# A change to a kernel

A Trainium2 kernel in raw Bass. Each change is traced through the code before it is run; then its result is given, and at the end why.

## The inputs

From the reference program:

~~~python
kernel_name = 'mk_flamingo_gated_d2_seqx_r8_9b3e4b'
~~~

The reference program's inputs, by name, type and shape:

~~~text
x: float32 [16, 128, 256]
ctx_2048: float32 [16, 128, 256]
mask_BxS2_if1: int32 [16, 128]
g_xattn: float32 [2]
g_ffn: float32 [2]
L0_xattn_ln_w: float32 [256]
L0_xattn_ln_b: float32 [256]
L0_xattn_wq: float32 [2048, 256]
L0_xattn_wq_scale: float32 []
L0_xattn_q_in_scale: float32 [256]
L0_xattn_wqx: float32 [2048, 256]
L0_xattn_wqx_scale: float32 []
L0_xattn_qx_in_scale: float32 [256]
L0_xattn_wk: float32 [1024, 256]
L0_xattn_wk_scale: float32 []
L0_xattn_k_in_scale: float32 [256]
L0_xattn_wv: float32 [1024, 256]
L0_xattn_wv_scale: float32 []
L0_xattn_v_in_scale: float32 [256]
L0_xattn_w_kv_x: float32 [2048, 256]
L0_xattn_qln_w: float32 [128]
L0_xattn_qln_b: float32 [128]
L0_xattn_kln_w: float32 [128]
L0_xattn_kln_b: float32 [128]
L0_xattn_qxln_w: float32 [128]
L0_xattn_qxln_b: float32 [128]
L0_xattn_kxln_w: float32 [128]
L0_xattn_kxln_b: float32 [128]
L0_xattn_wproj: float32 [256, 4096]
L0_xattn_proj_w_scale: float32 []
L0_xattn_proj_in_scale: float32 []
L0_xattn_proj_smooth: float32 [4096]
L0_ffn_gate_w: float32 [704, 256]
L0_ffn_up_w: float32 [704, 256]
L0_ffn_down_w: float32 [256, 704]
L0_ffn_gate_s: float32 [704]
L0_ffn_up_s: float32 [704]
L0_ffn_down_s: float32 [256]
L1_xattn_w_q: float32 [256, 256]
L1_xattn_w_k: float32 [64, 256]
L1_xattn_w_v: float32 [64, 256]
L1_xattn_w_o: float32 [256, 256]
L1_xattn_b_o: float32 [256]
L1_ffn_w_gate: float32 [256, 8]
L1_ffn_w1: float32 [8, 256, 1024]
L1_ffn_w2: float32 [8, 1024, 256]
~~~

## The kernel

This version passes the check below. Parts that the changes do not touch are left out, as marked.

~~~python
from contextlib import ExitStack
import numpy as np
import concourse.bass as bass
from concourse import mybir
F32 = mybir.dt.float32
FR = mybir.dt.float32r
BF16 = mybir.dt.bfloat16
I32 = mybir.dt.int32
U32 = mybir.dt.uint32
U16 = mybir.dt.uint16
ALU = mybir.AluOpType
ACT = mybir.ActivationFunctionType
AX = mybir.AxisListType.X
# ... lines 14 to 19 left out
N = G * NB
# ... lines 21 to 35 left out
def small_columns():
    at, n = {}, 0
    for name in SMALL:
        at[name] = n
        n += WIDTH.get(name, 1)
# ... lines 41 to 49 left out
def build(nc, x, xctxT, maskT, maskrow, small, wqT, wqxT, wkT, wvT, wkvT, smooth, wprojT, gateT, upT, downT, downs,
# ... lines 51 to 53 left out
    with ctx:
# ... lines 55 to 65 left out
        B1 = psum("B1", [128, 512])
        B2 = psum("B2", [128, 512])
        SS = psum("SS", [128, 512])
# ... lines 69 to 74 left out
        X = sb("X", [128, NB, H])
# ... lines 76 to 174 left out
        mx = [sb(f"mx{i}", [128, 4], BF16) for i in range(2)]
# ... lines 176 to 195 left out
        s_proja, s_proj, s_sqa, s_sqb, s_vev, s_red, s_rstd, s_mul, s_mulk, s_Tq, s_T, s_evk = (
            sem(n) for n in ("proja", "proj", "sqa", "sqb", "vev", "red", "rstd", "mul", "mulk", "Tq", "T", "evk"))
        s_S, s_mx, s_ST, s_ex, s_LO, s_y0, s_ys, s_rb, s_T2, s_rt, s_C, s_add = (
            sem(n) for n in ("S", "mx", "ST", "ex", "LO", "y0", "ys", "rb", "T2", "rt", "C", "add"))
# ... lines 200 to 277 left out
            sp.wait_ge(s_vq, i - 1)
            sp.wait_ge(s_vs[b % 2], stored(g // 2, b))
            sp.dma_start(V[i % 7][:, 1, 0:128], v_d[g, S * b:S * b + S, :]).then_inc(s_ld[i % 2], 16)
        def sp_store_keys(sp, i):
            g, b = divmod(i, NB)
            sp.wait_ge(s_evk, i + 1)
            sp.dma_start(kt_d[g // 2, :, S * b:S * b + S], KT[i % 2][:, 256:384]).then_inc(s_kst[i % 2], 16)
        def sp_load_keys(sp, i):
            g, b = divmod(i, NB)
            sp.wait_ge(s_ST, i - 1)
            sp.wait_ge(s_kst[b % 2], stored(g // 2, b))
            sp.dma_start(KT[i % 2][:, 0:128], kt_d[g // 2, :, S * b:S * b + S]).then_inc(s_mr[i % 2], 16)
        def sp_proj_weights(sp, g):
            sp.wait_ge(s_wl, 2 * g + 2)
            for part in range(2):
                r0 = 2048 * part + 256 * g
                sp.dma_start(WR[:, 512 * part:512 * part + 512].rearrange("p (c n) -> p c n", c=2),
                             wprojT[r0:r0 + 256, :].rearrange("(c p) n -> p c n", p=128)).then_inc(s_w, 16)
        def sp_smooth(sp, g):
            if g == 0:
                sp.wait_ge(s_sr, 32)
            if g > 1:
                sp.wait_ge(s_vq, 16 * (g - 2) + 16)
            for part in range(2):
                r0 = 2048 * part + 256 * g
                sp.dma_start(RSM[g % 2][:, :, 1 - part, :],
                             rsm_d[0:1, r0:r0 + 256].rearrange("a (j d) -> a j d", j=2).broadcast_to([128, 2, 128])).then_inc(
                                 s_rsm[g % 2], 16)
        def sp_context(sp, i):
            q4, c = divmod(i, 2)
            if i:
                sp.wait_ge(s_ctx, i)
            sp.dma_start(CR[:], xc[:, c, 512 * q4:512 * q4 + 512]).then_inc(s_c, 16)
        def sp_attention_0(sp):
            xv = x.rearrange("b p h -> p b h")
            sp.dma_start(X[:, 0:4, :], xv[:, 0:4, :]).then_inc(s_x[0], 16)
            sp_context(sp, 0)
            sp_weights(sp, 0, 0)
            sp_weights(sp, 0, 1)
            sp.wait_ge(s_srv, 1)
            sp.dma_start(rsm_d.rearrange("a (c d) -> (a c) d", d=256), SRR).then_inc(s_sr, 16)
            sp_values_smooth(sp, 0)
            sp_smooth(sp, 0)
            for i in range(1, 4):
                sp.dma_start(X[:, 4 * i:4 * i + 4, :], xv[:, 4 * i:4 * i + 4, :]).then_inc(s_x[i], 16)
            sp_context(sp, 1)
            sp_proj_weights(sp, 0)
            for n in range(N + 9):
                if n % 4 == 0 and n <= 12:
                    sp_store_tokens(sp, n // 4)
                if 0 <= n - 4 < N and (n - 4) // NB % 2 == 0:
                    sp_store_keys(sp, n - 4)
                if NB <= n - 3 < N and (n - 3) // NB % 2:
                    sp_load_keys(sp, n - 3)
                if 0 <= n - 1 < N and (n <= NB or set_of((n - 1) // NB) == "v"):
                    sp_store_values(sp, n - 1)
                if NB <= n < N:
                    sp_load_values(sp, n)
                for q4 in range(4):
                    if n == 12 + 4 * (q4 > 1) or n > 16 and (n - 4 * q4 - 4) % NB == 0:
                        g = 1 if n <= 16 else (n - 4 * q4 - 4) // NB + 1
                        if set_of(g):
                            sp_load_tokens(sp, g, q4)
                for at_, g in weight_steps(n):
                    if at_ == W_LOAD0:
                        sp_weights(sp, g, 0)
                        sp_smooth(sp, g)
                        if set_of(g) == "v":
                            sp_values_smooth(sp, g)
                    if at_ == W_LOAD1:
                        sp_weights(sp, g, 1)
                    if at_ == W_LOADP:
                        sp_proj_weights(sp, g)
                if n < 12 and n % 4 < 2:
                    sp_context(sp, 2 * (n // 4 + 1) + n % 4)
        def pe_quad_turn(pe, q4):
            pe.wait_ge(s_zv, q4 + 1)
            if q4 == 0:
                pe.wait_ge(s_ident, 1)
            if q4 in (1, 2):
# ... lines 358 to 363 stand in the diff
                for j in range(4):
                    i = pe.transpose(bank[:, 128 * j:128 * j + 128], z_of(4 * q4 + j)[:, 128 * c:128 * c + 128], identf[:])
                i.then_inc(s_qturn, 1)
        def pe_first_values(pe, i):
            q4, b = divmod(i, 4)
            if b == 0:
                pe.wait_ge(s_q, 8 * q4 + 8)
            if i == 0:
                pe.wait_ge(s_lnt, 4)
            if i >= 4:
                pe.wait_ge(s_evk, i - 3)
            xv_ = XK[2 * (q4 % 2) + 1][:].bitcast(F32)
            for c in range(2):
                t = pe.matmul(B2[:, 256:512], xv_[:, c, S * b:S * b + S], WV0[:, c, :], start=c == 0, stop=c == 1)
            t.then_inc(s_v0, 1)
        def pe_proj(pe, i):
            g, b = divmod(i, NB)
            wh, wl = WH[g % 2], WL[g % 2]
            bs = slice(S * b, S * b + S)
            q4, j = divmod(b, 4)
            if b == 0:
                pe.wait_ge(s_wl, 2 * g + 2)
            if g == 0 and j == 0:
                pe.wait_ge(s_q, 8 * q4 + 4)
            if i:
                pe.wait_ge(s_sqa, i)
            for k in range(2):
                for c in range(2):
                    pe.matmul(PA[:, 256 * k:256 * k + 256], XQ[:, k, c, bs], wh[:, c, 256 * k:256 * k + 256],
                              start=c == 0, stop=False)
                    t = pe.matmul(PA[:, 256 * k:256 * k + 256], XQ[:, k, c, bs], wl[:, c, 256 * k:256 * k + 256],
                                  start=False, stop=c == 1)
            t.then_inc(s_proja, 1)
            if i:
                pe.wait_ge(s_vev, i)
            if g == 0 and j:
                pe_first_values(pe, i)
            if g == 0 and j == 0:
                pe.wait_ge(s_ctx, 2 * q4 + 2)
            for c in range(2):
                pe.matmul(PA[:, 512:768], CH[:, c, bs], wh[:, c, 512:768], start=c == 0, stop=False)
                pe.matmul(PA[:, 512:768], CH[:, c, bs], wl[:, c, 512:768], start=False, stop=False)
                t = pe.matmul(PA[:, 512:768], CL[:, c, bs], wh[:, c, 512:768], start=False, stop=c == 1)
            if i == 0:
                pe.wait_ge(s_identb, 2)
                pe_quad_turn(pe, 1)
            if set_of(g):
                if g == 0 and j == 0:
                    pe.wait_ge(s_q, 8 * q4 + 6)
                if g and j == 0:
                    pe.wait_ge(s_ct[q4], 16 * g)
                xk = XK[q4 if g else 2 * (q4 % 2)]
                for c in range(2):
                    pe.matmul(PA[:, 768:1024], xk[:, c, S * j:S * j + S], wh[:, c, 768:1024], start=c == 0, stop=False)
                    t = pe.matmul(PA[:, 768:1024], xk[:, c, S * j:S * j + S], wl[:, c, 768:1024], start=False, stop=c == 1)
            t.then_inc(s_proj, 1)
            if g == 0 and j == 0:
# ... lines 421 to 426 stand in the diff
                if h == 4:
                    pe.wait_ge(s_mulk, i + 1)
                    if i + 4 <= NB:
                        pe.wait_ge(s_vb, i + 4)
                o = 128 * (0, 0, 0, 0, 1, 0, 2)[h]
                dst = B1[:, 128 * h:128 * h + 128] if h < 4 else B2[:, o:o + 128]
                t = pe.transpose(dst, QN[i % 4][:, 128 * h:128 * h + 128], identf[:])
                if h == 3:
                    t.then_inc(s_Tq, 1)
# ... lines 436 to 454 stand in the diff
            for h in range(4):
                t = pe.matmul(SS[:, 128 * h:128 * h + 128], m[:, h:h + 1].broadcast_to([128, 128]), negib[:],
                              start=False, stop=h == 3)
            t.then_inc(s_ST, 1)
        def pe_weigh(pe, i):
            p, v = PP[i % 2], (V[i % 7], VR1[i % 4])
            pe.wait_ge(s_vq, i + 1)
            if i == N - 1:
                pe.wait_ge(s_ex, N)
            if i:
                pe.wait_ge(s_y0, i)
            for h in range(4):
                z, j = divmod(h, 2)
                t = pe.matmul(PO[:, z, 129 * j:129 * j + 129], p[:, 128 * h:128 * h + 128], v[j][:, 1 - z, :], start=True, stop=True)
            t.then_inc(s_LO, 1)
        def pe_turn(pe, i):
            pe.wait_ge(s_rb, i + 1)
            if i:
                pe.wait_ge(s_add, i)
            for h in range(4):
                t = pe.transpose(PT[:, 128 * h:128 * h + 128], RB[i % 2][:, 128 * h:128 * h + 128], identb[:])
            t.then_inc(s_T2, 1)
        def pe_outproj(pe, i):
            g = i // NB
            pe.wait_ge(s_rt, i + 1)
            if i % NB == 0:
                pe.wait_ge(s_pl, g + 1)
            for n, w in enumerate((PH[g % 2], PLo[g % 2])):
                for h in range(4):
                    t = pe.matmul(PC[:, 0:256], RT[:, 128 * h:128 * h + 128], w[:, h, :], start=n == 0 and h == 0,
                                  stop=n == 1 and h == 3)
            t.then_inc(s_C, 1)
        def pe_turn_z(pe, q4):
# ... lines 488 to 493 stand in the diff
                for j in range(4):
                    t = pe.transpose(bank[:, 128 * j:128 * j + 128], z_of(4 * q4 + j)[:, 128 * c:128 * c + 128], identf[:])
                t.then_inc(s_tz, 1)
# ... lines 497 to 514 stand in the diff
                    pe_quad_turn(pe, 2 if n == 3 else 3)
                if N + 5 <= n < N + 8:
                    pe_turn_z(pe, n - N - 5)
        def act_quad_turned(a, q4):
            for c, bank in ((0, B1), (1, B2)):
                a.wait_ge(s_qturn, 2 * q4 + c + 1)
                if q4 and c == 0:
                    a.wait_ge(s_qm, 8 * q4)
                a.activation(LNT[:, c], bank[:], ACT.Identity, bias=col("ln_b", c), scale=col("ln_w", c)).then_inc(s_lnt, 1)
        def act_quad_scale(a, q4, n):
            k, c = divmod(n, 2)
            i = 8 * q4 + n
            a.wait_ge(s_lnt, 2 * q4 + c + 1)
            if i == 0:
                a.wait_ge(s_sc, 1)
            if i >= 3:
                a.wait_ge(s_qs, i - 2)
            a.activation(QY[i % 3][:], LNT[:, c], ACT.Copy, scale=scn[:, k, c:c + 1])
            if i >= 2:
                a.wait_ge(s_qs, i - 1)
            a.activation(QM[i % 2][:], LNT[:, c], ACT.Abs, scale=scq[:, k, c:c + 1]).then_inc(s_qm, 1)
        def act_context(a, i):
            q4, c = divmod(i, 2)
            a.wait_ge(s_c, 16 * (i + 1))
            a.activation(CH[:, c, 512 * q4:512 * q4 + 512], CR[:], ACT.Copy).then_inc(s_ch, 1)
        def act_weights_scale(a, c):
            raw = raws(0)[c]
            a.wait_ge(*ready_w(0, c))
            for s0, s1, k in ((0, 256, 0), (256, 512, 1), (768, 1024, 2)):
                a.activation(raw[:, s0:s1], raw[:, s0:s1], ACT.Copy, scale=csc[:, k, c:c + 1])
            a.activation(WV0[:, c], WV0[:, c], ACT.Copy, scale=csc[:, 3, c:c + 1]).then_inc(s_wsc, 1)
        def act_weights_upper(a, g, c):
            a.wait_ge(s_wcen, 2 * g + c + 1)
            if g > 1 and c == 0:
                a.wait_ge(s_proj, 16 * (g - 2) + 16)
            n = width(g)
            a.activation(WH[g % 2][:, c, 0:n], raws(g)[c][:, 0:n], ACT.Copy).then_inc(s_wh, 1)
        def act_weights_proj(a, g):
            a.wait_ge(*ready_p(g))
            if g == 1:
                a.wait_ge(s_q, 32)
            if g > 1:
                a.wait_ge(s_C, 16 * (g - 2) + 16)
            a.activation(PH[g % 2][:].rearrange("p c n -> p (c n)"), WR[:], ACT.Copy).then_inc(s_ph, 1)
        def act_evac(a, i):
            a.wait_ge(s_Tq, i + 1)
            for n, o in (("q", 0), ("qx", 256)):
                a.activation(QT[i % 2][:, o:o + 256], B1[:, o:o + 256], ACT.Identity, bias=col(n + "b"), scale=col(n + "w"))
            g, b = divmod(i, NB)
            a.wait_ge(s_T, i + 1)
            t = a.activation(KT[i % 2][:, 128:256], B2[:, 128:256], ACT.Identity, bias=col("kxb"), scale=col("kxw"))
            if g % 2 == 0:
                if i >= 2:
                    a.wait_ge(s_kst[i % 2], stored(g // 2, b - 2))
                t = a.activation(KT[i % 2][:].rearrange("p (n t) -> p n t", t=128)[:, ::2, :],
                                 B2[:, 0:384].rearrange("p (n t) -> p n t", t=128)[:, ::2, :], ACT.Identity, bias=col("kb"),
                                 scale=col("kw"))
            t.then_inc(s_evk, 1)
        def act_scale_keys(a, i):
            j, h = divmod(i, 2)
            if h == 0:
                a.wait_ge(s_rstd, j + 1)
            for k in range(4, heads(i // NB)):
                q = QN[i % 4][:, 128 * k:128 * k + 128]
                t = a.activation(q, q, ACT.Copy, scale=yy[j % 2][:, h, k:k + 1])
            t.then_inc(s_mulk, 1)
        def act_expo(a, i):
            a.wait_ge(s_ST, i + 1)
            a.activation(PP[i % 2], SS[:], ACT.Exp, scale=SC0).then_inc(s_ex, 1)
        def act_turned(a, i):
            a.wait_ge(s_T2, i + 1)
            a.activation(RT[:], PT, ACT.Copy).then_inc(s_rt, 1)
        def act_copy_square(a, i):
            q = QN[i % 4]
            a.wait_ge(s_proja, i + 1)
            a.activation(q[:, 0:512], PA[:, 0:512], ACT.Copy)
            if i:
                a.wait_ge(s_red, i)
            a.activation(SQ[:, 0:512], PA[:, 0:512], ACT.Square).then_inc(s_sqa, 1)
            g, b = divmod(i, NB)
# ... lines 595 to 608 left out
        def act_turn_z(a, q4):
            for c, bank in ((0, B1), (1, B2)):
                a.wait_ge(s_tz, 2 * q4 + c + 1)
                a.activation(XF[:, c, 512 * q4:512 * q4 + 512], bank[:], ACT.Copy).then_inc(s_xf, 1)
        def act_attention_0(a):
            a.dma_start(sm[:], small).then_inc(s_small, 16)
            a.dma_start(SR, smooth.rearrange("a (c d) -> (a c) d", d=256)).then_inc(s_sr, 16)
            a.wait_ge(s_small, 16)
            a.activation(th[:], sm[:, AT["gx0"]:AT["gx0"] + 4], ACT.Tanh).then_inc(s_th, 1)
            act_context(a, 0)
            a.wait_ge(s_sc, 1)
            act_weights_scale(a, 0)
            act_weights_scale(a, 1)
            act_quad_turned(a, 0)
            for k in range(8):
                act_quad_scale(a, 0, k)
                if k == 3:
                    act_weights_upper(a, 0, 0)
                    act_weights_upper(a, 0, 1)
                    act_context(a, 1)
            act_quad_turned(a, 1)
            for n in range(N + 9):
                if quad_at(n):
                    q4, k = quad_at(n)
                    act_quad_scale(a, q4, k)
                    act_quad_scale(a, q4, k + 1)
                if 0 <= n - 4 < N:
                    act_evac(a, n - 4)
                if 0 <= n - 5 < N:
                    act_expo(a, n - 5)
                if 0 <= n - 7 < N:
                    act_turned(a, n - 7)
                if 0 <= n - 3 < N:
                    act_scale_keys(a, n - 3)
                if n < N:
                    act_copy_square(a, n)
                if n == 1:
                    act_weights_proj(a, 0)
                for at_, g in weight_steps(n):
                    if at_ == W_SPLIT0 or at_ == W_SPLIT1:
                        act_weights_upper(a, g, at_ == W_SPLIT1)
                    if at_ == W_PROJ:
                        act_weights_proj(a, g)
                if n < 12 and 1 <= n % 4 <= 2:
                    act_context(a, 2 * (n // 4 + 1) + n % 4 - 1)
                if n in (3, 7):
                    act_quad_turned(a, 2 if n == 3 else 3)
                if n in (N + 6, N + 7):
                    act_parts(a, n - N - 6)
                if N + 5 <= n < N + 8:
                    act_turn_z(a, n - N - 5)
                if n == N + 4:
                    act_gate_up_parts(a)
        def dve_quad_round(v, q4, n):
            i = 8 * q4 + n
            y, m, s_ = QY[i % 3], QM[i % 2], QS[i % 2]
            v.wait_ge(s_qm, i + 1)
            if i >= 2:
                v.wait_ge(s_q, i - 1)
            v.scalar_tensor_tensor(out=s_[:], in0=m[:], scalar=QMIN, in1=y[:], op0=ALU.max, op1=ALU.add).then_inc(*vs.up())
            v.wait_ge(*vs.at())
            v.scalar_tensor_tensor(out=s_[:], in0=m[:], scalar=QMIN, in1=s_[:], op0=ALU.max, op1=ALU.subtract).then_inc(s_qs, 1)
        def dve_variances(v, q4):
            v.wait_ge(s_x[q4], 16)
            moments(v, xr, quads[q4])
            r = slice(4 * q4, 4 * q4 + 4)
            v.tensor_scalar(rt[:, 0, r], mv[:, r, 1], 1.0 + EPS, EPS * EPS, ALU.mult, ALU.add).then_inc(s_lguess, 1)
        def dve_normalised(v, q4):
            v.wait_ge(s_lroot, q4 + 1)
            scaled(v, xr, z_of, quads[q4], s_zv)
        def dve_weights_centre(v, g, c):
            i = 2 * g + c
            v.wait_ge(s_wsc, i + 1)
            if i >= 2:
                v.wait_ge(s_wcen, i - 1)
            for h, n in ((0, 4), (5, heads(g) - 4)):
                w_ = raws(g)[c][:, 128 * h:128 * h + 128 * n].rearrange("p (h d) -> p h d", d=128)
                m = wm[:, c, min(h, 4):min(h, 4) + n]
                v.tensor_reduce(m, w_, AX, ALU.add).then_inc(*vs.up())
                v.wait_ge(*vs.at())
                v.tensor_scalar(m, m, 1.0 / 128, None, ALU.mult).then_inc(s_wmean, 1)
        def dve_weights_lower(v, c):
            v.wait_ge(s_wh, c + 1)
# ... lines 692 to 698 stand in the diff
            v.scalar_tensor_tensor(out=X[:, b, :], in0=PC[:, 0:256], scalar=cx[:, 0:1], in1=X[:, b, :], op0=ALU.mult,
                                   op1=ALU.add).then_inc(s_add, 1)
        def dve_reduce(v, i):
            j, h = divmod(i, 2)
            n = heads(i // NB)
            v.wait_ge(s_sqb, i + 1)
            v.tensor_reduce(vv[j % 2][:, h, 0:n], SQ[:, 0:128 * n].rearrange("p (h d) -> p h d", d=128), AX,
                            ALU.add).then_inc(s_red, 1)
        def dve_mul(v, i):
            j, h = divmod(i, 2)
            y, q = yy[j % 2], QN[i % 4][:].rearrange("p (h d) -> p h d", d=128)
            if h == 0:
                v.wait_ge(s_rstd, j + 1)
            v.tensor_tensor(q[:, 0:4], q[:, 0:4], y[:, h, 0:4].unsqueeze(2).broadcast_to([128, 4, 128]),
                            ALU.mult).then_inc(s_mul, 1)
        def dve_values_scaled(v, i):
            v.wait_ge(s_vev, i + 1)
            if i >= NB:
                v.wait_ge(s_ld[i % 2], 16 * ((i - NB) // 2 + 1))
# ... lines 718 to 724 stand in the diff
            v.wait_ge(*vs.at())
# ... lines 726 to 731 stand in the diff
            if i:
                v.wait_ge(s_rb, i)
            v.tensor_scalar(M[:].bitcast(U16), Y[:].bitcast(U16), 0x7FFF, None, ALU.bitwise_and).then_inc(*vs.up())
            v.wait_ge(*vs.at())
            v.tensor_scalar(M[:], M[:], QMIN, None, ALU.max).then_inc(*vs.up())
            v.wait_ge(*vs.at())
            v.scalar_tensor_tensor(out=YS[:], in0=Y[:], scalar=1.0 / TWO20, in1=M[:], op0=ALU.mult, op1=ALU.add).then_inc(s_ys, 1)
        def dve_attention_0(v):
            v.wait_ge(s_ident, 1)
            v.tensor_copy(identb[:], identf[:]).then_inc(s_identb, 1)
            v.tensor_scalar(negib[:], identf[:], -1.0, None, ALU.mult).then_inc(s_identb, 1)
            v.wait_ge(s_small, 16)
            v.tensor_tensor(cx[:], col("pws"), col("pis"), ALU.mult).then_inc(*vs.up())
            v.wait_ge(*vs.at())
            v.wait_ge(s_th, 1)
            v.tensor_tensor(cx[:], cx[:], th[:, 0:1], ALU.mult).then_inc(s_cx, 1)
            for k in range(4):
                v.reciprocal(scq[:, k, :], sm[:, AT[kinds[k]]:AT[kinds[k]] + 2]).then_inc(*vs.up())
            v.wait_ge(*vs.at())
            for k in range(4):
                v.tensor_scalar(scn[:, k, :], scq[:, k, :], -1.0, None, ALU.mult).then_inc(*vs.up())
                v.tensor_scalar(csc[:, k, :], sm[:, AT[kinds[k]]:AT[kinds[k]] + 2], col(scales[k]), None, ALU.mult)
            v.wait_ge(*vs.at())
            v.tensor_scalar(scq[:], scq[:], TWO20, None, ALU.mult).then_inc(s_sc, 1)
            v.wait_ge(s_sr, 16)
            v.reciprocal(SRR, SR).then_inc(*vs.up())
            v.wait_ge(*vs.at())
            v.tensor_tensor(SRR[:, 128:256], SRR[:, 128:256], SR[:, 0:128], ALU.mult).then_inc(s_srv, 1)
            dve_variances(v, 0)
            dve_normalised(v, 0)
            dve_weights_centre(v, 0, 0)
            dve_weights_centre(v, 0, 1)
            for k in range(8):
                dve_quad_round(v, 0, k)
                if k == 3:
                    dve_weights_lower(v, 0)
                    dve_weights_lower(v, 1)
                    dve_variances(v, 1)
                if k == 5:
                    dve_normalised(v, 1)
# ... lines 772 to 779 stand in the diff
                    dve_reduce(v, n - 1)
                if 0 <= n - 3 < N:
                    dve_mul(v, n - 3)
                if quad_at(n):
# ... lines 784 to 789 stand in the diff
                    dve_values_scaled(v, n - 2)
                for at_, g in weight_steps(n):
                    if at_ == W_CENTRE0 or at_ == W_CENTRE1:
                        dve_weights_centre(v, g, at_ == W_CENTRE1)
                if n in (0, 2):
                    dve_normalised(v, 2 + n // 2)
                if n == N + 5:
                    dve_gate_parts(v)
                for q4 in range(3):
                    last = N - NB + 4 * q4 + 3
                    if n == last + 8:
                        v.wait_ge(s_add, last + 1)
                        root_input(v, range(4 * q4, 4 * q4 + 4))
                    if n == last + 9:
                        v.wait_ge(s_lroot, q4 + 5)
                        scaled(v, xr, z_of, range(4 * q4, 4 * q4 + 4), s_lnorm)
        def pool_quad_round(p, q4, n):
            k, c = divmod(n, 2)
            i = 8 * q4 + n
            ts = slice(512 * q4, 512 * q4 + 512)
            dst = XQ[:, k, c, ts] if k < 2 else XK[2 * (q4 % 2) + k - 2][:, c, :]
            if q4 >= 2 and n == 4:
                p.wait_ge(s_proj, 4 * q4 - 4)
                p.wait_ge(s_xs[q4 % 2], 32)
            p.wait_ge(s_qs, i + 1)
            if n == 0:
                p.wait_ge(s_lnt, 2 * q4 + 2)
            p.tensor_scalar(dst, QS[i % 2][:], 448.0, -448.0, ALU.min, ALU.max).then_inc(s_q, 1)
        def pool_context(p, i):
            q4, c = divmod(i, 2)
            ts = slice(512 * q4, 512 * q4 + 512)
            p.wait_ge(s_ch, i + 1)
            p.tensor_tensor(CL[:, c, ts], CR[:], CH[:, c, ts], ALU.subtract).then_inc(s_ctx, 1)
        def pool_weights_scale(p, g, c):
            raw = raws(g)[c]
            p.wait_ge(*ready_w(g, c))
            scaled_ = [(0, 256, 0), (256, 512, 1)]
            if set_of(g):
                scaled_.append((768, 1024, 2 if set_of(g) == "k" else 3))
            for s0, s1, k in scaled_:
                t = p.tensor_scalar(raw[:, s0:s1], raw[:, s0:s1], csc[:, k, c:c + 1], None, ALU.mult)
            t.then_inc(s_wsc, 1)
        def pool_first_weights_centre(p, c):
            raw = raws(0)[c]
            p.wait_ge(s_wsc, c + 1)
            for n_, (h, n) in enumerate(((0, 4), (5, 3))):
                w_ = raw[:, 128 * h:128 * h + 128 * n].rearrange("p (h d) -> p h d", d=128)
                m = wm[:, c, min(h, 4):min(h, 4) + n]
                p.wait_ge(s_wmean, 2 * c + n_ + 1)
                t = p.tensor_tensor(w_, w_, m.unsqueeze(2).broadcast_to([128, n, 128]), ALU.subtract)
            t.then_inc(*ps.up())
        def pool_first_weights_smooth(p, c):
            raw = raws(0)[c]
            if c == 0:
                p.wait_ge(*ps.at())
                p.wait_ge(s_rsm[0], 32)
                p.wait_ge(s_rsv, 16)
            w_ = WV0[:, c].rearrange("p (g d) -> p g d", g=2)
            p.tensor_tensor(w_, w_, RSV[:], ALU.mult)
            p.tensor_tensor(raw[:, 512:640], raw[:, 512:640], RSM[0][:, 0, 0], ALU.mult).then_inc(s_wcen, 1)
        def pool_weights_centre(p, g, c):
            i = 2 * g + c
            p.wait_ge(s_wsc, i + 1)
            if c == 0:
                p.wait_ge(s_rsm[g % 2], 32 * (g // 2 + 1))
            raw = raws(g)[c]
            p.tensor_tensor(raw[:, 512:640], raw[:, 512:640], RSM[g % 2][:, 0, 0], ALU.mult)
            if g == 0 or set_of(g) == "v":
                w_ = (raw[:, 768:1024] if g else WV0[:, c]).rearrange("p (g d) -> p g d", g=2)
                p.wait_ge(s_rsv, 16 * ((g + 1) // 2 + 1))
                p.tensor_tensor(w_, w_, RSV[:], ALU.mult)
            for n_, (h, n) in enumerate(((0, 4), (5, heads(g) - 4))):
                w_ = raw[:, 128 * h:128 * h + 128 * n].rearrange("p (h d) -> p h d", d=128)
                m = wm[:, c, min(h, 4):min(h, 4) + n]
                p.wait_ge(s_wmean, 2 * i + n_ + 1)
                t = p.tensor_tensor(w_, w_, m.unsqueeze(2).broadcast_to([128, n, 128]), ALU.subtract)
            t.then_inc(s_wcen, 1)
        def pool_weights_lower(p, g, c):
            p.wait_ge(s_wh, 2 * g + c + 1)
            n = width(g)
# ... lines 870 to 940 left out
        LG = sb("LG", [128, NB, E])
# ... lines 942 to 987 left out
        bank = {0: (SS, POa), 1: (POb, PC)}
# ... lines 989 to 1054 left out
        def pe_down(pe, b):
            q4, j = divmod(b, 4)
            ps_ = (B1, B2)[b % 2]
# ... lines 1058 to 1085 left out
        def pe_last_turn(pe):
            pe.wait_ge(s_xf, 6)
            pe.wait_ge(s_lnorm, layer_norm_count(1, 3))
            for c, ps_ in ((0, B1), (1, B2)):
# ... lines 1090 to 1092 left out
        def turn_banks(q4):
            return (SS[:], PC[:]) if q4 == 2 else PAh
        def proj_banks(q4):
            return (SS[:], PC[:]) if q4 == 2 else PAh
# ... lines 1097 to 1168 left out
        def act_last_turn(a):
            for c, ps_ in ((0, B1), (1, B2)):
# ... lines 1171 to 1257 left out
        def dve_down(v, b):
            v.wait_ge(s_down, b + 1)
            v.tensor_tensor(X[:, b, :], (B1, B2)[b % 2][:, 0:H], X[:, b, :], ALU.add).then_inc(s_fx, 1)
# ... lines 1261 to 1363 left out
        OT = B1
        TR = [SS[:], PC[:]]
# ... lines 1366 to 1384 left out
        def maxima_bank(b):
            return OT if b else SS
# ... lines 1387 to 1390 left out
        def turn_bank(u):
            return {2 * NB - 2: POa, 2 * NB - 1: POb}.get(u, TR[u % 2])
# ... lines 1393 to 1464 left out
        def pe_raw(pe, i):
# ... lines 1466 to 1470 left out
            elif i < 8:
                pe.wait_ge(s_mx, maxima_read(i - 1, 1))
# ... lines 1473 to 1476 left out
            for half in range(2):
                if i >= 8:
                    pe.wait_ge(s_mx, maxima_read(i, half) - 3)
# ... lines 1480 to 1487 left out
        def pe_max_turn(pe, b):
            pe.wait_ge(s_mx, maxima_read(4 * b + 3, 1))
# ... lines 1490 to 1496 left out
        def pe_shifted_1(pe, i):
# ... lines 1498 to 1500 left out
            if i:
                pe.wait_ge(s_ex, N + i)
# ... lines 1503 to 1521 left out
        def pe_turn_1(pe, u):
# ... lines 1523 to 1526 left out
            if b == NB - 1:
                pe.wait_ge(s_ex, N + N1)
# ... lines 1529 to 1537 left out
        def pe_out_turn(pe, b):
# ... lines 1539 to 1545 left out
            for c in range(2):
                t = pe.transpose(SS[:, 128 * c:128 * c + 128], AO[b % 2][:, 128 * c:128 * c + 128], identf[:])
# ... lines 1548 to 1559 left out
        def pe_next_turn(pe, b):
# ... lines 1561 to 1563 left out
            elif b < 10:
                pe.wait_ge(s_mx, maxima_read(N1 - 1, 1))
# ... lines 1566 to 1577 left out
        def pe_last_queries_turn(pe, c):
            pe.wait_ge(s_lnorm, layer_norm_count(2, 3))
            pe.wait_ge(s_y0, N + 2 * c + 1)
            for j in range(4):
                t = pe.transpose(SS[:, 128 * j:128 * j + 128], z_of(12 + j)[:, 128 * c:128 * c + 128], identf[:])
            t.then_inc(s_qtt, 1)
        def pe_last_queries_proj(pe, ti):
            pe.wait_ge(s_qxt, 8)
            pe.wait_ge(s_y0, N + 2 * ti + 5)
            for c in range(2):
                t = pe.matmul(SS[:], WQ[:, c, 128 * ti:128 * ti + 128], XF[:, c, 1536:2048], start=c == 0, stop=c == 1)
# ... lines 1589 to 1651 left out
        def act_expo_1(a, i):
# ... lines 1653 to 1656 left out
            a.activation(P1[i % 4][:], STB, ACT.Exp, bias=mcf[:, b:b + 1], scale=SC1).then_inc(s_ex, 1)
# ... lines 1658 to 1665 left out
        def act_out_turn(a, b):
# ... lines 1667 to 1669 left out
            a.activation(AOT[:].rearrange("p c n -> p (c n)"), SS[:, 0:256], ACT.Copy).then_inc(s_oe, 1)
# ... lines 1671 to 1674 left out
        def act_last_queries_turned(a, c):
            a.wait_ge(s_qtt, 7 + c)
            a.activation(XF[:, c, 1536:2048], SS[:], ACT.Copy).then_inc(s_qxt, 1)
        def act_last_queries_upper(a, ti):
# ... lines 1679 to 1681 left out
            a.activation(QS2[1][:, ti, 0, :], SS[:], ACT.Copy).then_inc(s_qpa, 1)
# ... lines 1683 to 1717 left out
        def dve_maximum_1(v, i):
# ... lines 1719 to 1722 left out
            for half in range(2):
                o = 16 * half + 4 * d
                v.tensor_reduce(mxb[b % 2][:, o:o + 4], raw_bank(i, half).rearrange("p (a m) -> p a m", m=128), AX,
                                ALU.max).then_inc(s_mx, 1)
        def dve_normalise(v, u):
            b, hb = divmod(u, 2)
            t4 = turn_bank(u).rearrange("p (h y c) -> p h y c", h=2, c=32)
            v.wait_ge(s_T2, N + u + 1)
            if u == 2 * NB - 1:
                v.wait_ge(s_y0, N + u)
            v.reciprocal(rl[:], t4[:, :, :, 8]).then_inc(*vs.up())
            v.wait_ge(*vs.at())
            if hb == 0 and b >= 2:
                v.wait_ge(s_ot1, b - 1)
            o = AO[b % 2][:, 128 * hb:128 * hb + 128].rearrange("p (y h d) -> p h y d", y=8, h=2)
            v.tensor_tensor(o, t4[:, :, :, 0:8], rl[:].unsqueeze(3).broadcast_to([128, 2, 8, 8]), ALU.mult).then_inc(s_y0, 1)
# ... lines 1739 to 1773 left out
        def dve_last_queries_middle(v, ti):
            v.wait_ge(s_qpa, 13 + 2 * ti)
            v.tensor_tensor(RQ[ti], SS[:], QS2[1][:, ti, 0, :], ALU.subtract).then_inc(s_qr, 1)
# ... lines 1777 to 1779 left out
        def dve_attention_1(v):
# ... lines 1781 to 1790 left out
            for n in range(8, LAST):
                u = every(n, 2, 14, 2 * NB - 2)
                if u is not None:
                    dve_normalise(v, u)
# ... lines 1795 to 1826 left out
                if n == 73:
                    dve_normalise(v, 30)
            dve_normalise(v, 31)
# ... lines 1830 to 1853 left out
        def pool_select(p, i):
            p.wait_ge(s_ex, N + i + 1)
# ... lines 1856 to 1895 left out
        OH = sb("OH", [128, NB, E])
# ... lines 1897 to 1919 left out
        MX, SUM, REST, LOC, WGT = (rm[:, i, :] for i in range(5))
        OHB = R[:, :, 2, :]
        locs = POa[:, 0:128]
        SETS = (range(0, 12), range(12, NB))
        who = (B1[:, 0:3 * E], B1[:, 3 * E:6 * E])
        whose = (B1[:, 6 * E:9 * E], B1[:, 9 * E:12 * E])
        who_kez = B1[:, 0:6 * E].rearrange("p (z k e) -> p k e z", z=2, k=3)
# ... lines 1927 to 2001 left out
        def pe_hidden_1(pe, x_, f2):
            i, n = x_ % 2, 4 * x_ + f2
            ps_ = (SS, B2)[n % 2]
# ... lines 2005 to 2016 left out
        def pe_output(pe, x_):
# ... lines 2018 to 2023 left out
            for s2 in range(2):
                ps_ = (B1, PC)[s2]
# ... lines 2026 to 2032 left out
        def pe_keep_clock(pe, n):
            for _ in range(n):
                pe.matmul(SS[:], identb[:], onesb[:].unsqueeze(1).broadcast_to([128, 4, 128]), start=True, stop=True)
# ... lines 2036 to 2071 left out
        def act_gelu(a, x_, f2):
# ... lines 2073 to 2077 left out
            a.activation(hf, (SS, B2)[n % 2][:], GELU).then_inc(s_silu, 1)
# ... lines 2079 to 2097 left out
        def dve_weights(v):
            v.wait_ge(s_exp, 1)
            v.tensor_reduce(SUM, L2[:], AX, ALU.add).then_inc(*vs.up())
# ... lines 2101 to 2112 left out
        def dve_place_weights(v):
            v.wait_ge(s_whose, 1)
            for z in range(2):
                t = v.tensor_reduce(W8[:, :, z], whose[z].rearrange("p (k e) -> p e k", k=3), AX, ALU.add)
            t.then_inc(s_wgt, 1)
        def dve_choose(v, k):
            bs, n = blocks(k), len(SETS[k])
            lg, oh, mx, one = LG[:, bs, :], OH[:, bs, :], MX[:, bs], OHB[:, bs, :]
# ... lines 2121 to 2124 left out
            v.tensor_reduce(mx, lg, AX, ALU.max).then_inc(*vs.up())
            v.wait_ge(*vs.at())
            v.tensor_tensor(oh, lg, bc(mx, n), ALU.is_equal).then_inc(*vs.up())
# ... lines 2128 to 2130 left out
            v.tensor_reduce(first, oh, AX, ALU.max).then_inc(*vs.up())
            v.wait_ge(*vs.at())
            v.tensor_tensor(one, oh, bc(first, n), ALU.is_equal).then_inc(s_oh, 1)
            v.tensor_tensor(lg, lg, bc(mx, n), ALU.subtract).then_inc(s_sub, 1)
# ... lines 2135 to 2137 left out
        def dve_queue_places(v, k):
# ... lines 2139 to 2143 left out
            v.tensor_reduce(LOC[:, bs], OH[:, bs, :], AX, ALU.add).then_inc(*vs.up())
# ... lines 2145 to 2190 left out
        def dve_output(v, x_):
# ... lines 2192 to 2194 left out
            for z in range(2):
                v.wait_ge(s_down, F16 + 2 * x_ + z + 1)
                v.scalar_tensor_tensor(out=EO[i][:, z, :], in0=(B1, PC)[z][:, 0:H], scalar=W8[:, x_, z:z + 1],
# ... lines 2198 to 2291 left out
def lay_out(a):
# ... lines 2293 to 2310 left out
    small = np.ascontiguousarray(np.concatenate([cols(vec[n], WIDTH.get(n, 1)) for n in SMALL], axis=1))
# ... lines 2312 to 2335 left out
~~~

## The check

Each version is built for the chip and then run in the instruction-level simulator with its race detector on. The run must end, and the outputs must be finite and agree with the reference within bounds. A version can fail by a data race, a semaphore race, a deadlock, NaN or inf, wrong values, a read of memory that it has not written, or a refusal by the build. The simulator fills memory that was never written with NaN and refuses most reads of bytes that still belong to an earlier tile. The race detector takes semaphore waits and drains, with what follows from them, as order. Queue order serves between TensorE's matmuls and transposes, except in the row-tile case below; on another engine it does not order a compute instruction's write after an earlier compute instruction's read, whatever the distance. It also counts as data races, when nothing orders them, two engines on one PSUM bank and 32-partition quadrant, reads included; two matmuls from different row tiles of one tiling mode into one bank and quadrant; and two Pool instructions in which different Q7 cores both read or both write the same 16 partitions, the cores being counted from each operand's start partition. A wait on an engine's compute instruction covers its earlier compute instructions. Most reads of SBUF or PSUM bytes last written under another tensor's name are refused, padding included.

## Change 1, to the kernel above

~~~diff
--- before.py
+++ after.py
@@ -358,6 +358,7 @@
                 pe.wait_ge(s_lnt, 2 * q4)
             if q4 == 3:
                 pe.wait_ge(s_evk, 4)
+                pe.wait_ge(s_mx, 4)
             if q4 > 1:
                 pe.wait_ge(s_vb, 4 * q4 - 4)
             for c, bank in ((0, B1), (1, B2)):
@@ -421,6 +422,8 @@
                 pe_first_values(pe, i)
         def pe_trans(pe, i, turned):
             pe.wait_ge(s_mul, i + 1)
+            if i:
+                pe.wait_ge(s_mx, i)
             if turned:
                 pe.wait_ge(s_lnt, turned)
             for h in range(heads(i // NB)):
@@ -436,19 +439,18 @@
             t.then_inc(s_T, 1)
         def pe_scores(pe, i):
             q, k = high(QT[i % 2][:]), high(KT[i % 2][:])
-            if i:
-                pe.wait_ge(s_ex, i)
-            else:
-                pe.wait_ge(s_evk, 1)
+            pe.wait_ge(s_evk, i + 1)
             if i // NB % 2:
                 pe.wait_ge(s_mr[i % 2], stored(i // NB // 2, i % NB))
             for h in range(4):
-                t = pe.matmul(SS[:, 128 * h:128 * h + 128], q[:, 128 * h:128 * h + 128],
+                t = pe.matmul(B1[:, 128 * h:128 * h + 128], q[:, 128 * h:128 * h + 128],
                               k[:, 128 * (h // 2):128 * (h // 2) + 128], start=True, stop=True)
             t.then_inc(s_S, 1)
         def pe_shifted(pe, i):
             q, k, m = QT[i % 2], KT[i % 2], mx[i % 2]
             pe.wait_ge(s_mx, i + 1)
+            if i:
+                pe.wait_ge(s_ex, i)
             for z in range(2):
                 pe.matmul(SS[:, 256 * z:256 * z + 256], k[:, 128 * z:128 * z + 128], q[:, 256 * z:256 * z + 256],
                           start=z == 0, stop=False)
@@ -488,6 +490,7 @@
             pe.wait_ge(s_lnorm, q4 + 1)
             if q4 == 0:
                 pe.wait_ge(s_evk, N)
+                pe.wait_ge(s_mx, N)
             else:
                 pe.wait_ge(s_xf, 2 * q4)
             for c, bank in ((0, B1), (1, B2)):
@@ -497,18 +500,18 @@
         def pe_attention_0(pe):
             pe_quad_turn(pe, 0)
             for n in range(N + 9):
+                if 0 <= n - 4 < N:
+                    pe_trans(pe, n - 4, {4: 6, 8: 8}.get(n))
                 if 0 <= n - 6 < N:
                     pe_weigh(pe, n - 6)
-                if 0 <= n - 4 < N:
-                    pe_trans(pe, n - 4, {4: 6, 8: 8}.get(n))
                 if 0 <= n - 5 < N:
                     pe_shifted(pe, n - 5)
                 if 0 <= n - 7 < N:
                     pe_turn(pe, n - 7)
+                if 0 <= n - 4 < N:
+                    pe_scores(pe, n - 4)
                 if n < N:
                     pe_proj(pe, n)
-                if 0 <= n - 4 < N:
-                    pe_scores(pe, n - 4)
                 if 0 <= n - 7 < N:
                     pe_outproj(pe, n - 7)
                 if n in (3, 7):
@@ -692,7 +695,7 @@
             v.tensor_tensor(WL[0][:, c], raws(0)[c], WH[0][:, c], ALU.subtract).then_inc(s_wl, 1)
         def dve_maximum(v, i):
             v.wait_ge(s_S, i + 1)
-            v.tensor_reduce(mx[i % 2][:], SS[:].rearrange("p (h d) -> p h d", d=128), AX, ALU.max).then_inc(s_mx, 1)
+            v.tensor_reduce(mx[i % 2][:], B1[:].rearrange("p (h d) -> p h d", d=128), AX, ALU.max).then_inc(s_mx, 1)
         def dve_add(v, i):
             b = i % NB
             v.wait_ge(s_C, i + 1)
@@ -718,7 +721,7 @@
             if i >= 4:
                 v.wait_ge(s_LO, i - 3)
             v.tensor_tensor(VR1[i % 4][:, :, 0:128], V[i % 7][:, :, 0:128], RSM[i // NB % 2][:, 1], ALU.mult).then_inc(s_vq, 1)
-        def dve_quant(v, i):
+        def dve_normalise(v, i):
             o = PO[:, :, 0:258].rearrange("p z (j d) -> p z j d", d=129)
             v.wait_ge(s_LO, i + 1)
             v.reciprocal(RL[:].rearrange("p (z j) -> p z j", z=2), o[:, :, :, 128]).then_inc(*vs.up())
@@ -726,6 +729,7 @@
             v.tensor_tensor(Y[:].rearrange("p (z j d) -> p z j d", z=2, j=2), o[:, :, :, 0:128],
                             RL[:].rearrange("p (z j) -> p z j", z=2).unsqueeze(3).broadcast_to([128, 2, 2, 128]),
                             ALU.mult).then_inc(s_y0, 1)
+        def dve_quant(v, i):
             v.wait_ge(s_y0, i + 1)
             v.tensor_scalar(Y[:], Y[:], QMAX, -QMAX, ALU.min, ALU.max).then_inc(*vs.up())
             v.wait_ge(*vs.at())
@@ -772,8 +776,6 @@
             dve_variances(v, 2)
             dve_variances(v, 3)
             for n in range(N + 9):
-                if 0 <= n - 5 < N:
-                    dve_maximum(v, n - 5)
                 if 0 <= n - 8 < N:
                     dve_add(v, n - 8)
                 if 0 <= n - 1 < N:
@@ -784,6 +786,10 @@
                     q4, k = quad_at(n)
                     dve_quad_round(v, q4, k)
                     dve_quad_round(v, q4, k + 1)
+                if 0 <= n - 6 < N:
+                    dve_normalise(v, n - 6)
+                if 0 <= n - 4 < N:
+                    dve_maximum(v, n - 4)
                 if 0 <= n - 6 < N:
                     dve_quant(v, n - 6)
                 if 0 <= n - 2 < N:
~~~

### Trace

1. Hunks in order.
 - `pe_quad_turn`: for q4 = 3, adds a wait s_mx >= 4. Banks B1, B2.
 - `pe_trans`: adds `pe.wait_ge(s_mx, i)` for i > 0. Banks B1, B2.
 - `pe_scores`: always waits s_evk i+1 and loses the s_ex wait; the output moves from SS to B1.
 - `pe_shifted`: adds s_ex i. Bank SS.
 - `pe_turn_z`: adds s_mx N for q4 = 0.
 - `pe_attention_0`: trans goes ahead of weigh, scores ahead of proj.
 - `dve_maximum`: reads B1.
 - `dve_quant`: split; its first half becomes `dve_normalise(v, i)` (PO, RL, Y, s_LO, s_y0).
 - `dve_attention_0`: maximum goes from n-5 at the head to n-4 after the quad rounds; normalise runs at n-6 before it, quant after it.

2. Is B1 free when trans(i) writes it? Its last reader is maximum(i-1), which increments s_mx to i. `pe.wait_ge(s_mx, i)` gives exactly that. For i = 0 the bank holds quad 2, and `turned` = 6 waits s_lnt 6. At n = 8, trans(4) waits s_mx 4 and s_lnt 8. B1 is safe on entry.

3. Do scores(i) collide in B1 with ScalarE's evacuation? `act_evac(i)` reads B1 twice and then B2, and increments s_evk to i+1 at the end. Scores wait s_evk i+1, which covers the earlier activations. Each head has its own columns with start=True and stop=True, so nothing accumulates across heads. The following `pe_first_values` writes B2 after s_evk i-3, which is evac(i-4). At n = 7, scores(3) fill B1 and quad turn 3 then overwrites it; the new s_mx 4 names maximum(3). At the end, s_mx N orders maximum(N-1) before the z turn. Every handover of B1 has a wait.

4. SS now has one writer, shifted(i), and one reader, expo(i). The reader of i-1 is closed by `pe.wait_ge(s_ex, i)`. The z = 0 matmul has start set, which clears the bank's bits over the written quadrants. The z = 1 columns then find clear bits and overwrite. The Trainium skill's PSUM page states that rule, so dropping the scores write leaves no stale sum.

5. Does weigh(n-6) still know that expo(n-6) has finished? The old cover was the s_ex wait in scores, and shifted's new wait comes after weigh. At n = 6, trans(2) waits s_mulk 3 at h = 4, which is scale_keys(2) in ACT trip 5. That trip runs evac(1), expo(0), then scale_keys(2), so expo(0) is covered, and because trans now precedes weigh the cover is in time. At n = N+4 there is no trans. There outproj(N-4) in trip N+3 waited s_rt N-3, which is act_turned(N-4), behind expo(N-2) in that ACT trip. weigh(N-1) waits s_ex N outright. PP is ordered on all trips.

6. mx and QT reuse: maximum(i) writes mx[i%2], which shifted(i-2) read. It waits s_S i+1, and scores(i) in PE trip i+4 follow shifted(i-2) in trip i+3. evac(i) writes QT[i%2] after trans(i), itself behind shifted(i-2) and scores(i-2). Neither leaves an open reader.

7. The split of quant, by its body: the write of RL follows the read by the previous multiply, covered by quant(i-1)'s s_y0 wait. The write of Y follows `v.wait_ge(*vs.at())` on the reciprocal, and that covers the older read of Y in quant(i-1). Quant keeps s_rb i before YS. Maximum in between touches only B1 and mx. As written, the two halves are sound.

8. Queue cycles, with that body assumed: DVE trip n runs add(n-8), reduce(n-1), mul(n-3), normalise(n-6), maximum(n-4), quant(n-6). PE trip n reaches scores(n-4) after weigh(n-6), shifted(n-5) and turn(n-7). These ask for s_y0 n-6 and s_mx n-4 (DVE trip n-1), s_rb n-6 (quant(n-7) in trip n-1, through YS) and s_add n-7 (add(n-8), ahead of normalise in DVE trip n). Each is met by earlier queue work, so the intended schedule moves.

9. The new name: who defines `dve_normalise` when the call runs? The printed code has a second one at the same indentation, in the attention-1 part: `def dve_normalise(v, u):` with `v.wait_ge(s_T2, N + u + 1)`. No new top-level function is printed between the two. The later part uses B1, SS, PC, identf, s_T2, s_y0 and s_ex directly, the counts running on from N, so both definitions appear to be locals of `build`. Its other stage helpers carry a suffix (`dve_maximum_1`, `pe_turn_1`, `act_expo_1`), as one shared scope requires. Python resolves a local helper at call time. If `dve_attention_0` is called after the attention-1 definitions exist, its `dve_normalise(v, n - 6)` is the attention-1 function.

10. When is `dve_attention_0` called? The calling lines are left out. The printed shape is one function per engine and phase (`dve_attention_0`, `dve_attention_1`), which fits per-engine bodies at the end of build. `act_attention_0` also calls `act_parts` and `act_gate_up_parts`, and `dve_attention_0` calls `dve_gate_parts`; no printed definition precedes them. That supports late calls without proving them.

11. Following the rebound call at n = 6: u = 0, b = 0, hb = 0. `turn_bank(0)` is TR[0] = SS, so the call builds. VectorE then waits s_T2 >= N+1. At that point s_T2 is 0, since pe_turn(0) first runs in PE trip 7. All of attention 0 gives it only N increments; number N+1 comes from attention 1's turns.

12. The PE side: weigh(0) in trip 6 completes. VectorE, stuck in trip 6, never reaches maximum(2), so s_mx stays at 2. In PE trip 6, shifted(1) needs s_mx 2 and passes. turn(-1) is absent, and scores(2) and proj(6) may pass. In trip 7, trans(3) waits s_mx 3 (and s_mul 4), which VectorE would have to supply. PE stops there and never reaches attention 1. VectorE waits on PE and PE on VectorE, on every schedule.

13. Weighing: the bank move and its waits hold, the riskiest being weigh's read of PP, closed by s_mulk and s_rt. The fault is the reused name `dve_normalise`, which the later definition replaces in a shared scope. It would surface as a hang at the first trip with n-6 = 0, before any output. The remaining doubt is only the unseen call site; were attention 0 emitted before the second definition, the version should pass. The forecast is a deadlock.

Verdict before the run: it deadlocks (chance of passing: 10 in 100).

### Result

The version deadlocked.

~~~text
DeadlockException: Deadlock detected!
simulate(): machine quiescent with 40 timeline(s) still parked — deadlock:
  core 0 I-12220: parked on SemWait { wait: SyncWait { sync_type: semaphore, id: 165, ant_name: Some("s_Tq"), wait_mode: sem_ge_imm, wait_value: Some(4), wait_reg: None }, receive_overhead_ns: 8 }
  core 0 I-16153: parked on SemWait { wait: SyncWait { sync_type: semaphore, id: 176, ant_name: Some("s_T2"), wait_mode: sem_ge_imm, wait_value: Some(129), wait_reg: None }, receive_overhead_ns: 7 }
[cut]
~~~

## Trying a fix

Steps 9, 11 and 12 found this fault. The wait for `s_T2` at 129 is the rebound call's N + u + 1 with u = 0, so N is 128; `s_Tq` at 4 is `act_evac(3)`, behind the stopped `pe_trans(3)`. The rest is cut. Attention 0's helper needs its own name.

~~~diff
--- before.py
+++ after.py
@@ -722,5 +722,5 @@
                 v.wait_ge(s_LO, i - 3)
             v.tensor_tensor(VR1[i % 4][:, :, 0:128], V[i % 7][:, :, 0:128], RSM[i // NB % 2][:, 1], ALU.mult).then_inc(s_vq, 1)
-        def dve_normalise(v, i):
+        def dve_normalise_0(v, i):
             o = PO[:, :, 0:258].rearrange("p z (j d) -> p z j d", d=129)
             v.wait_ge(s_LO, i + 1)
@@ -788,5 +788,5 @@
                     dve_quad_round(v, q4, k + 1)
                 if 0 <= n - 6 < N:
-                    dve_normalise(v, n - 6)
+                    dve_normalise_0(v, n - 6)
                 if 0 <= n - 4 < N:
                     dve_maximum(v, n - 4)
~~~

With its own name, the call at n - 6 runs the body that waits `s_LO` and raises `s_y0`, so VectorE reaches `dve_maximum`, and attention 1 keeps its `dve_normalise`. No count or space changes. The hang came before most B1 handovers had run, so a race there could still show. Steps 2 to 8 argue against one; the left-out Pool and `s_rstd` code is the remaining doubt. Chance of passing: 88 in 100.

The patched version passed the check.

The run confirms the cause: with a name of its own the helper runs its own body and the check passes, though the patched version was not run on a chip. The patch cures the fault and gives up nothing: the B1 move, the new waits and the reordered trips all stay. No second clash of helper names shows in the printed lines. The pass covers the hunks together and proves none alone.

## Why change 1 failed

The rule comes from Python: a helper called inside a body is looked up when the call runs, so of two definitions of one name in one scope, a body that runs after both gets the later. Before the change these lines were safe because the work stood inside `dve_quant`, and attention 1's `def dve_normalise(v, u):` was the sole printed bearer of its name.

A chip would hang too: the waits are unsatisfiable in the program itself, which the Trainium skill's page Debugging Trainium Hangs lists as a cause of hangs.

The trace in hindsight. The forecast was right. Step 9 decided it, by spotting the second `def dve_normalise(v, u):`, and steps 11 and 12 followed it to the stop. One detail in step 12 is off: "(and s_mul 4), which VectorE would have to supply". `dve_mul(v, 3)` stands ahead of the call in VectorE trip 6, so s_mul is already 4 and s_mx 3 alone is missing. Step 9 also overstates the naming pattern: `pe_raw`, `pe_max_turn`, `pe_out_turn` and `pool_select` in the later part carry no suffix, so only names that would clash needed one. Steps 9 and 10 rested on left-out lines, the scope and the call site of `dve_attention_0`; the wait for 129 settles that the later definition was reached. The pass of the patched version supports steps 2 to 8, on the bank B1 handovers, SS, PP and the split of quant, as far as the simulator goes.

To carry over. When a change adds or renames a helper inside one large build function, search the whole function for a second definition of that name, since a body that runs after both gets the later one. If there is one, put the index that the first call passes into that definition's waits.
